# A change to a kernel

A Trainium2 kernel in raw Bass. Each change is traced through the code before it is run; then its result is given, and at the end why.

## The inputs

From the reference program:

~~~python
kernel_name = 'mk_decoder_postln_d1_seqx_r4_54f300'
~~~

The reference program's inputs, by name, type and shape:

~~~text
x: float32 [1, 2048, 256]
ctx_1024: float32 [1, 1601, 256]
L0_attn_wq: float32 [256, 256]
L0_attn_bq: float32 [256]
L0_attn_wk: float32 [256, 256]
L0_attn_bk: float32 [256]
L0_attn_wv: float32 [256, 256]
L0_attn_bv: float32 [256]
L0_attn_wo: float32 [256, 256]
L0_attn_bo: float32 [256]
L0_xattn_learnable_matrix: float32 [256, 256]
L0_ffn_shared_w1: float32 [1024, 256]
L0_ffn_shared_w2: float32 [256, 1024]
L0_ffn_experts_w1: float32 [8, 1024, 256]
L0_ffn_experts_w2: float32 [8, 256, 1024]
L0_ffn_gate_w: float32 [8, 256]
~~~

## The kernel

This version passes the check below. Parts that the changes do not touch are left out, as marked.

~~~python
import numpy as np
import concourse.bass as bass
from concourse import mybir
from contextlib import ExitStack
S = 2048
D = 256
H = 16
DH = D // H
CTX = 1601
HID = 1024
NE = 8
P = 128
DC = D // P
NT = S // P
QB = 512
NQ = S // QB
TPQ = QB // P
HC = HID // P
# ... lines 19 to 21 left out
NX = NE + 1
WE = 2 * DC * HID
WU = NX * WE // H
TB = 2
# ... lines 26 to 31 stand in the diff
MROW = 96
ZROW = SLOTS * DH
NSTACK = 4
# ... lines 35 to 38 left out
VW = 32
# ... lines 40 to 79 left out
def load_stack(sp, qstack, kstack, q_split, k_split, h, slot, signal):
    for s in range(SLOTS):
        for dst, src, half in ((qstack, q_split, s // 2), (kstack, k_split, s % 2)):
            sp.dma_start(dst[s * DH:(s + 1) * DH, slot, :], src[half, bass.ds(h * DH, DH), :]).then_inc(signal, 16)
# ... lines 84 to 86 left out
def decoder_layer(nc, x, xT, ctx_n, ctxT, wq, wk, wv, wo, b_qk, bv, bo, lm, w_all, gT, out):
    f32, f16, bf16, u32 = mybir.dt.float32, mybir.dt.float16, mybir.dt.bfloat16, mybir.dt.uint32
    ALU = mybir.AluOpType
    ACT = mybir.ActivationFunctionType
    X = mybir.AxisListType.X
# ... lines 92 to 111 stand in the diff
            attn = two.enter_context(nc.sbuf_tensor("attn", [P, NT, DH + D], f32))
            with ExitStack() as three:
                bo_rows = three.enter_context(nc.sbuf_tensor("bo_rows", [P, D], f32))
                values = three.enter_context(nc.sbuf_tensor("values", [P, H, NT, VW], f32))
                qstack = three.enter_context(nc.sbuf_tensor("qstack", [P, NSTACK, S], f16))
                kstack = three.enter_context(nc.sbuf_tensor("kstack", [P, NSTACK, S], f16))
# ... lines 118 to 120 left out
                project(nc, f32, f16, ALU, ACT, x, xT, ctx_n, ctxT, wq, wk, wv, wo, b_qk, bv, bo, lm, gT,
                        q_split, k_split, sorted_x, res, wo_split, xm, gate_split, bo_rows, ident32, eps_col,
                        attn, values, qstack, kstack, ident16, hide_keys, partial, X)
# ... lines 124 to 131 stand in the diff
    es = ExitStack()
    with es:
        def sb(name, shape, dt):
            return es.enter_context(nc.sbuf_tensor(name, shape, dt))
        def sem(name):
            return es.enter_context(nc.semaphore(name))
        xT_sb = sb("xT_sb", [P, DC, S], f32)
        x_split = sb("x_split", [P, 2, DC, S], f16)
        w_in = sb("w_in", [P, 4, DC, D], f32)
        w_split = sb("w_split", [P, 3, 2, DC, D], f16)
        g_in = sb("g_in", [P, DC, NE], f32)
        lm_sb = sb("lm_sb", [P, DC, D], f32)
        ctxT_sb = sb("ctxT_sb", [P, DC, CTX], f32)
        ctx_sb = sb("ctx_sb", [P, CT, D], f32)
        t_act = sb("t_act", [P, CT, D], f32)
        b_cols = sb("b_cols", [P, 2, DC], f32)
# ... lines 148 to 154 stand in the diff
        tps = [es.enter_context(nc.psum_tensor(f"tps{i}", [P, D], f32)) for i in range(2)]
        mps = es.enter_context(nc.psum_tensor("mps", [P, DC, D], f32))
        xT_in = [sem(f"xT_in{q}") for q in range(NQ)]
        qk_w_in, vo_w_in, small_in, ctx_in, res_in = sem("qk_w_in"), sem("vo_w_in"), sem("small_in"), sem("ctx_in"), sem("res_in")
        first_stack_in, piece_ready, piece_done = sem("first_stack_in"), sem("piece_ready"), sem("piece_done")
        rows_zeroed, rows_stored = sem("rows_zeroed"), sem("rows_stored")
        pool_zeroed, pool_done, stacks_set = sem("pool_zeroed"), sem("pool_done"), sem("stacks_set")
        hi_done, split_done = sem("hi_done"), sem("split_done")
        qk_ready, qk_copied, qk_hi, qk_lo = sem("qk_ready"), sem("qk_copied"), sem("qk_hi"), sem("qk_lo")
        qk_stored = [sem(f"qk_stored{n}") for n in range(4)]
        bias_scaled = sem("bias_scaled")
        v_ready, v_done = sem("v_ready"), sem("v_done")
        t_ready, t_done, m_ready, m_copied = sem("t_ready"), sem("t_done"), sem("m_ready"), sem("m_copied")
        block = es.enter_context(nc.Block())
        @block.sync
        def _(sp):
# ... lines 171 to 186 left out
                    for half in range(2):
                        sp.dma_start((q_split, k_split)[what][half, c * P:(c + 1) * P, q * QB:(q + 1) * QB],
                                     qk16[:, n, half, :]).then_inc(qk_stored[n], 16)
# ... lines 190 to 200 stand in the diff
            nc.scalar.dma_start(b_cols[:], b_qk).then_inc(small_in, 16)
            nc.scalar.dma_start(g_in[:], gT.rearrange("(c p) n -> p c n", p=P)).then_inc(small_in, 16)
            nc.scalar.dma_start(bo_rows[:], bo.partition_broadcast(P)).then_inc(small_in, 16)
# ... lines 204 to 209 left out
            def first_half_x(q):
                cols = slice(q * QB, (q + 1) * QB)
# ... lines 212 to 226 left out
            nc.scalar.activation(wo_split[:, 0], w_in[:, 3], ACT.Copy).then_inc(hi_done, 1)
            nc.scalar.activation(gate_split[:, 0], g_in[:], ACT.Copy).then_inc(hi_done, 1)
            for t in range(CT):
                n = P if t < CT - 1 else CLAST
                act.wait_ge(t_ready, t + 1)
# ... lines 232 to 238 stand in the diff
            nc.gpsimd.memset(ident16[:], 0.0).then_inc(pool_zeroed, 1)
            nc.gpsimd.memset(hide_keys[:], 0.0).then_inc(pool_zeroed, 1)
            nc.gpsimd.memset(partial[:], NEG * 10.0).then_inc(pool_done, 1)
            pool.wait_ge(pool_zeroed, 4)
            nc.gpsimd.affine_select(out=ident16[:], in_=ident16[:], compare_op=ALU.not_equal, fill=1.0,
                                    base=0, pattern=[[-1, P]], channel_multiplier=1).then_inc(pool_done, 1)
            nc.gpsimd.affine_select(out=hide_keys[:], in_=hide_keys[:], compare_op=ALU.is_ge, fill=NEG,
                                    base=0, pattern=[[-1, P]], channel_multiplier=1).then_inc(pool_done, 1)
            nc.gpsimd.affine_select(out=ident32[:], in_=ident32[:], compare_op=ALU.not_equal, fill=1.0,
                                    base=0, pattern=[[-1, P]], channel_multiplier=1).then_inc(pool_done, 1)
# ... lines 249 to 256 left out
        def _(dve):
            def second_half(lo, hi, whole_, n):
                dve.wait_ge(hi_done, n)
                nc.vector.tensor_tensor(lo, whole_, hi, ALU.subtract).then_inc(split_done, 1)
# ... lines 261 to 265 left out
            for g in range(4 * NQ):
# ... lines 267 to 273 left out
                nc.vector.tensor_tensor(qk16[:, g % 4, 1], qk32[:, g % 2], qk16[:, g % 4, 0],
                                        ALU.subtract).then_inc(qk_lo, 1)
# ... lines 276 to 278 left out
            def take_piece(n):
                dve.wait_ge(piece_ready, n + 1)
                reduce_piece(nc, X, ALU, proj[n % 2], partial, n).then_inc(piece_done, 1)
            for t in range(NT):
                dve.wait_ge(v_ready, t + 1)
                nc.vector.tensor_tensor(values[:, :, t, 0:DH], vps[t % 2][:].rearrange("p (h d) -> p h d", d=DH),
                                        bv_rows[:].rearrange("p (h d) -> p h d", d=DH), ALU.add).then_inc(v_done, 1)
# ... lines 286 to 352 left out
def attend(nc, f32, f16, bf16, ALU, ACT, X, q_split, k_split, w_all, w_split_d, res, bo_rows, ident32, attn, values,
           qstack, kstack, ident16, hide_keys, partial):
    es = ExitStack()
    with es:
        def sb(name, shape, dt):
            return es.enter_context(nc.sbuf_tensor(name, shape, dt))
        def sem(name):
            return es.enter_context(nc.semaphore(name))
# ... lines 361 to 427 left out
        def _(pool):
# ... lines 429 to 436 left out
            nc.gpsimd.affine_select(out=hide_queries[:], in_=hide_queries[:], compare_op=ALU.is_ge, fill=NEG,
                                    base=0, pattern=[[1, P]], channel_multiplier=-1).then_inc(const_done, 1)
            for r in range(P // VW):
                pool.wait_ge(const_zero, 2 + r)
                nc.gpsimd.affine_select(out=fold[:], in_=fold[:], compare_op=ALU.not_equal, fill=1.0,
                                        base=-VW * r, pattern=[[-1, VW]], channel_multiplier=1).then_inc(const_zero, 1)
# ... lines 443 to 457 left out
            for g in range(NQ):
                tiles = slice(g * TPQ, (g + 1) * TPQ)
# ... lines 460 to 468 left out
        def _(act):
            act.wait_ge(const_done, 4)
            for half in range(2):
                for j in range(2):
                    at = (2 * half + j) * QB
# ... lines 474 to 497 left out
        def _(pe):
# ... lines 499 to 512 left out
            def scores_half(h, slot, s, half):
                qb, k0 = QUADS[s]
                pe.wait_ge(exp_done, h * (2 * NQUAD) + (2 * s + half + 1))
                at = 0
# ... lines 517 to 528 left out
            def weigh(h, slot, s, exps):
# ... lines 530 to 537 left out
                for j in range(TPQ):
                    w = half_width[s][j // 2][j % 2]
                    at = j // 2 * 2 * QB + (0 if j % 2 == 0 else half_width[s][j // 2][0])
# ... lines 541 to 583 left out
        def _(dve):
# ... lines 585 to 590 left out
            def norm_block(bank, col, n, qb):
                folded = bank[:, 0:TPQ * VW].rearrange("p (t v) -> p t v", v=VW)
                nc.vector.reciprocal(inv[:, qb], folded[:, :, DH:DH + 1]).then_inc(inv_ready, 1)
                dve.wait_ge(inv_ready, NQ + n)
                nc.vector.tensor_tensor(attn[:, qb * TPQ:(qb + 1) * TPQ, bass.ds(col, DH)], folded[:, :, 0:DH],
                                        inv[:, qb].broadcast_to([P, TPQ, DH]), ALU.mult).then_inc(ring_done, 1)
            nc.vector.memset(inv[:], 1.0).then_inc(inv_ready, NQ)
            for n in range(NEARLY, NPIECE):
                dve.wait_ge(ring_ready, n - NEARLY + 1)
                reduce_piece(nc, X, ALU, ring[n - NEARLY], partial, n).then_inc(ring_done, 1)
# ... lines 601 to 605 left out
            def head(i, j, last):
                h = i + j
                order = RING_OF_LAST if last else RING_OF_HEAD
                for entry, (kind, n) in enumerate(order):
# ... lines 610 to 614 left out
                    if kind == "piece":
                        reduce_piece(nc, X, ALU, bank, partial, n).then_inc(ring_done, 1)
# ... lines 617 to 624 left out
                nc.vector.scalar_tensor_tensor(out=w_out[:, j % 2, 1], in0=w_in[:, j % 2], scalar=WSCALE,
                                               in1=w_out[:, j % 2, 0], op0=ALU.mult, op1=ALU.subtract).then_inc(w_lo, 1)
# ... lines 627 to 629 left out
def address_first(engine, address):
    if not isinstance(address, int):
        engine.to_reg(address)
def turns(engine, head):
    with engine.Fori(0, H // NSTACK - 1) as k:
        for j in range(NSTACK):
# ... lines 636 to 655 stand in the diff
        NI = 3 * NQ
        NM = 2 * NQ
        PADT = NT // 2
# ... lines 659 to 661 left out
        yT = [yT32[:, i].rearrange("p c n -> p (c n)").bitcast(f16).rearrange("p (s c n) -> p s c n", s=2, c=DC)
# ... lines 663 to 668 left out
        shift = sb("shift", [P, 2, TPQ], f32)
        heads = attn[:].rearrange("p t d -> p (t d)")
        def region(first, *shape):
# ... lines 672 to 688 stand in the diff
        chosen = region(at + 2 * NT * NE, 2, NT, NE)
        best = sb("best", [P, 2, NT, 1], f32)
        first = sb("first", [P, NT, 1], f32)
        gap = sb("gap", [P, NT, 1], f32)
        gap_exp = sb("gap_exp", [P, NT, 1], f32)
        den = sb("den", [P, NT, 1], f32)
        before = sb("before", [P, P], f32)
        ones = sb("ones", [P, P], f32)
# ... lines 697 to 702 stand in the diff
        expert_of = sb("expert_of", [P, MAX_TILES], f32)
        xT = mats[:].bitcast(f16).rearrange("p (i s c n) -> p i s c n", i=2, s=2, c=DC)
        hid32 = sb("hid32", [P, 2, QB], f32)
        hid = work[:].bitcast(f16).rearrange("p (i s j n) -> p i s j n", i=2, s=2, j=HC)
        f_stats = sb("f_stats", [P, NT, 6], f32)
        f_mean_var = sb("f_mean_var", [P, NT, 2], f32)
# ... lines 709 to 712 left out
        ops = [es.enter_context(nc.psum_tensor(f"ops{i}", [P, TPQ, D], f32)) for i in range(2)]
        hps = [tps[b // DC][:, b % DC] for b in range(NB)]
        f_tps = [ops[0][:, TPQ // 2 * i:TPQ // 2 * (i + 1)].rearrange("p t d -> p (t d)").rearrange("p (c n) -> p c n", c=DC)
                 for i in range(2)]
# ... lines 717 to 723 stand in the diff
        sd_done, rstd_done, shift_done, ln_done = sem("sd_done"), sem("rstd_done"), sem("shift_done"), sem("ln_done")
# ... lines 725 to 736 stand in the diff
        block = es.enter_context(nc.Block())
        def los(n):
            return n + 1 if n < NQ else n + 1 - NQ
        def shared(n):
            if not isinstance(n, int) or R0 <= n < R1:
                return None
            return n if n < R0 else n - MAX_TILES
        def in_turn(engine, step, first, last, ahead=0):
            start, pairs = R0 + 2, (R1 - ahead - R0 - 2) // 2
            for n in range(first, start):
                step(n, n % 2)
            with engine.Fori(0, pairs) as k:
                for j in range(2):
# ... lines 750 to 757 stand in the diff
            for e in range(NE):
                sp.dma_start(weights[:, :, e * WE:(e + 1) * WE],
                             w_split_d[:, :, e * WE:(e + 1) * WE].rearrange("a p w -> p a w")).then_inc(routed_in, 16)
            for g in range(NT // TPQ):
                sp.wait_ge(scattered[g], 16 * 2 * TPQ)
# ... lines 763 to 784 stand in the diff
            for g in range(EARLY // TPQ):
                sp.wait_ge(early_final, min(TPQ * (g + 1), EARLY - BY_POOL))
                if g == EARLY // TPQ - 1:
# ... lines 788 to 791 left out
            save(EARLY // TPQ)
            sp.wait_ge(stored, 16 * (NT // TPQ))
        @block.gpsimd
        def _(pool):
            for dst, pattern, base in ((downward, [[0, 1], [-1, NE]], NE), (thresholds, [[0, 1], [TW, NT]], 0),
# ... lines 797 to 802 stand in the diff
            nc.gpsimd.memset(ones[:], 1.0).then_inc(consts_ready, 1)
            nc.gpsimd.memset(before[:], 1.0).then_inc(ones_zero, 1)
# ... lines 805 to 827 stand in the diff
                                        ALU.subtract, ALU.mult).then_inc(pool_final, 1)
        @block.scalar
        def _(act):
# ... lines 831 to 836 left out
            def normalise(n):
# ... lines 838 to 841 left out
                nc.scalar.activation(sd[:, n % 2], mean_var[:, n % 2, :, 1], ACT.Sqrt, bias=eps_col[:]).then_inc(sd_done, 1)
# ... lines 843 to 855 left out
            def first_half_x(n, parity):
                act.wait_ge(f_turned, n + 1)
                if not isinstance(n, int) or n >= 2:
                    act.wait_ge(h_ready, n * NB - NB)
                nc.scalar.activation(xT[:, parity, 0], f_tps[parity], ACT.Copy).then_inc(x_hi, 1)
            def activate(n, parity):
                for b in range(NB):
                    act.wait_ge(h_ready, n * NB + (b + 1))
                    if not isinstance(n, int) or n >= 1 or b >= 2:
                        act.wait_ge(hid_lo, n * NB + (b + 1 - 2))
                    nc.scalar.activation(hid32[:, b % 2], hps[b], ACT.Silu, scale=1.0 / WSCALE).then_inc(silu_done, 1)
                    act.wait_ge(silu_done, n * NB + (b + 1))
                    if not isinstance(n, int) or n >= 2:
                        act.wait_ge(y_ready, n - 1)
# ... lines 870 to 885 stand in the diff
                nc.scalar.activation(f_sd[:, first_tile:last_tile], f_mean_var[:, first_tile:last_tile, 1], ACT.Sqrt,
                                     bias=eps_col[:]).then_inc(f_sd_done, 1)
            def last_norm(t, signal):
                nc.scalar.activation(res[:, t], res[:, t], ACT.Identity, bias=f_shift[:, t:t + 1],
                                     scale=f_rstd[:, t:t + 1]).then_inc(signal, 1)
            deviation(0, EARLY)
            act.wait_ge(f_shift_done, 1)
            for t in range(EARLY - BY_POOL):
                last_norm(t, early_final)
            deviation(EARLY, NT)
# ... lines 896 to 899 left out
        def _(pe):
# ... lines 901 to 948 left out
            def turn(n, parity):
                t = shared(n)
                if t is None:
                    pe.wait_ge(rows_in[parity], rows_before(n, parity) + 16)
# ... lines 953 to 964 left out
            def widen(n, parity):
                at = column(n)
                pe.wait_ge(x_lo, n + 1)
                for b in range(NB):
                    if not isinstance(n, int) or n >= 1:
                        pe.wait_ge(silu_done, n * NB + (b + 1 - NB))
                    for j in range(HB):
                        m = 0
                        for k in range(DC):
                            for a, c in products:
                                mm = nc.tensor.matmul(hps[b][:, j * TW:(j + 1) * TW],
                                                      weights[:, a, bass.ds(at + (k * HID + (b * HB + j) * P), P)],
                                                      xT[:, parity, c, k], start=(m == 0), stop=(m == 5))
                                m += 1
                    mm.then_inc(h_ready, 1)
            def narrow(n, parity):
                at = column(n)
                if not isinstance(n, int) or n >= 2:
                    pe.wait_ge(y_done, n - 1)
                for i in range(TB):
                    m = 0
                    for j in range(HC):
                        if i == 0 and j % HB == 0:
                            pe.wait_ge(hid_lo, n * NB + (j // HB + 1))
                        for a, c in products:
                            mm = nc.tensor.matmul(yps[parity][:, i], hid[:, parity, a, j, i * P:(i + 1) * P],
                                                  weights[:, c, bass.ds(at + (WE // 2 + j * D), D)],
                                                  start=(m == 0), stop=(m == 3 * HC - 1))
                            m += 1
                mm.then_inc(y_ready, 1)
            def step(n, parity):
# ... lines 996 to 1005 stand in the diff
            pe.wait_ge(added, NI)
            turn(0, 0)
            turn(1, 1)
            pe.wait_ge(shared_in, 16)
            widen(0, 0)
            rank_tokens()
            in_turn(pe, step, 0, NALL, 2)
        @block.vector
        def _(dve):
            def lo(n):
# ... lines 1016 to 1018 left out
                nc.vector.tensor_tensor(yT[n % 2][:, 1], tps[n % 2][:], yT[n % 2][:, 0], ALU.subtract).then_inc(lo_done, 1)
            def add_residual(n):
# ... lines 1021 to 1025 left out
                nc.vector.tensor_tensor(summed[:, n % 2], ops[n % 2][:], res[:, g * TPQ:(g + 1) * TPQ], ALU.add).then_inc(added, 1)
# ... lines 1027 to 1029 left out
                for t in range(TPQ):
                    nc.vector.bn_stats(stats[:, n % 2, t], summed[:, n % 2, t]).then_inc(stats_done, 1)
                for t in range(TPQ):
                    dve.wait_ge(stats_done, n * TPQ + t + 1)
                    nc.vector.bn_aggr(mean_var[:, n % 2, t], stats[:, n % 2, t]).then_inc(aggr_done, 1)
            def find_scale(n):
                dve.wait_ge(sd_done, n + 1)
                nc.vector.reciprocal(rstd[:, n % 2], sd[:, n % 2]).then_inc(rstd_done, 1)
                dve.wait_ge(rstd_done, n + 1)
                nc.vector.scalar_tensor_tensor(out=shift[:, n % 2], in0=mean_var[:, n % 2, :, 0], scalar=-1.0,
                                               in1=rstd[:, n % 2], op0=ALU.mult, op1=ALU.mult).then_inc(shift_done, 1)
            def choose():
                steps = 0
                def then(instruction):
# ... lines 1044 to 1046 left out
                    dve.wait_ge(chosen_step, steps)
                dve.wait_ge(added, NI)
                dve.wait_ge(consts_ready, CONSTS)
# ... lines 1050 to 1059 left out
            def count_tiles():
                nc.vector.tensor_copy(scan[0][:, PADT:], picked).then_inc(count_step, 1)
                for k in range(4):
                    src, dst = scan[k % 2], scan[(k + 1) % 2]
                    dve.wait_ge(count_step, k + 1)
                    nc.vector.tensor_tensor(dst[:, PADT:], src[:, PADT:], src[:, PADT - 2 ** k:PADT - 2 ** k + NT],
                                            ALU.add).then_inc(count_step, 1)
            def place_tokens():
# ... lines 1068 to 1071 left out
                nc.vector.tensor_reduce(out=tscan[0][:, PADE:], in_=above, axis=X, op=ALU.add).then_inc(place_step, 1)
                for k in range(3):
                    src, dst = tscan[k % 2], tscan[(k + 1) % 2]
                    dve.wait_ge(place_step, 2 + k)
                    nc.vector.tensor_tensor(dst[:, PADE:], src[:, PADE:], src[:, PADE - 2 ** k:PADE - 2 ** k + NE],
                                            ALU.add).then_inc(place_step, 1)
                first_tile = tscan[1][:, PADE - 1:PADE - 1 + NE].rearrange("p (o e) -> p o e", o=1)
                dve.wait_ge(place_step, 5)
                nc.vector.scalar_tensor_tensor(out=place, in0=first_tile.broadcast_to([P, NT, NE]), scalar=float(TW),
                                               in1=rank, op0=ALU.mult, op1=ALU.add).then_inc(place_step, 1)
                dve.wait_ge(place_step, 6)
                for r in range(2):
                    nc.vector.tensor_tensor(chosen[:, r], hot[:, r], place, ALU.mult).then_inc(place_step, 1)
                dve.wait_ge(place_step, 8)
# ... lines 1086 to 1091 stand in the diff
                end_tile = tscan[1][:, PADE:].rearrange("p (o e) -> p o e", o=1)
                nc.vector.tensor_tensor(past[:], tile_no[:].broadcast_to([P, MAX_TILES, NE]),
                                        end_tile.broadcast_to([P, MAX_TILES, NE]), ALU.is_ge).then_inc(columns_step, 1)
                dve.wait_ge(columns_step, 1)
                nc.vector.tensor_reduce(out=expert_of[:], in_=past[:], axis=X, op=ALU.add).then_inc(columns_step, 1)
                dve.wait_ge(columns_step, 2)
                nc.vector.tensor_scalar(column_of[:], expert_of[:], NE - 1.0, float(WE), ALU.min, ALU.mult).then_inc(columns_ready, 1)
            def find_gates():
# ... lines 1100 to 1109 stand in the diff
                dve.wait_ge(product, n + 1)
                if n < NM:
                    add_residual(n)
# ... lines 1113 to 1119 left out
            def second_half_x(n, parity):
                dve.wait_ge(x_hi, n + 1)
                nc.vector.tensor_tensor(xT[:, parity, 1], f_tps[parity], xT[:, parity, 0], ALU.subtract).then_inc(x_lo, 1)
            def second_halves(n, parity):
                for b in range(NB):
                    chunks = slice(b * HB, (b + 1) * HB)
# ... lines 1126 to 1138 stand in the diff
                    nc.vector.tensor_scalar(held[:, tiles], yps[parity], 1.0 / WSCALE, None, ALU.mult).then_inc(y_done, 1)
                    return
                if t < HEAD:
                    dve.wait_ge(scattered[t * TB // TPQ], 16 * 2 * TPQ)
                nc.vector.scalar_tensor_tensor(out=res[:, tiles], in0=yps[parity], scalar=1.0 / WSCALE, in1=res[:, tiles],
                                               op0=ALU.mult, op1=ALU.add).then_inc(y_done, 1)
            def release():
                for g in range(HELD * TB // TPQ):
# ... lines 1147 to 1167 stand in the diff
                nc.vector.reciprocal(f_rstd[:, tiles], f_sd[:, tiles]).then_inc(f_rstd_done, 1)
# ... lines 1169 to 1207 stand in the diff
                nc.vector.tensor_scalar(res[:, t], res[:, t], f_mean_var[:, t, 0:1], f_rstd[:, t:t + 1],
                                        ALU.subtract, ALU.mult).then_inc(dve_final, 1)
def kernel(**inputs):
# ... lines 1211 to 1214 left out
    def lay_out(w1, w2):
        first = w1.reshape(NX, HID, DC, P).transpose(3, 0, 2, 1).reshape(P, NX, WE // 2)
        second = w2.reshape(NX, D, HC, P).transpose(3, 0, 2, 1).reshape(P, NX, WE // 2)
        return np.concatenate([first, second], axis=2).reshape(P, NX * WE)
# ... lines 1219 to 1239 left out
~~~

## The check

Each version is built for the chip and then run in the instruction-level simulator with its race detector on. The run must end, and the outputs must be finite and agree with the reference within bounds. A version can fail by a data race, a semaphore race, a deadlock, NaN or inf, wrong values, a read of memory that it has not written, or a refusal by the build. The simulator fills memory that was never written with NaN and refuses most reads of bytes that still belong to an earlier tile.

## Change 1, to the kernel above

~~~diff
--- before.py
+++ after.py
@@ -26,6 +26,8 @@
 TW = TB * P
 MAX_TILES = 2 * S // TW + NE - 1
 NSLOT = MAX_TILES * TW
+ROW = D + 4
+BEST_SLOT, TOKEN, GATE, GATE_DIFF = range(D, ROW)
 NEG = -1.0e30
 WSCALE = 256.0
 SLOTS = 4
@@ -92,20 +94,20 @@
     q_split = nc.dram_tensor("q_split", (2, D, S), f16).ap()
     k_split = nc.dram_tensor("k_split", (2, D, S), f16).ap()
     w_split_d = nc.dram_tensor("w_split_d", (2, P, NX * WE), f16).ap()
-    sorted_x = nc.dram_tensor("sorted_x", (NSLOT, D), f32).ap()
-    sorted_y = nc.dram_tensor("sorted_y", (NSLOT, D), f32).ap()
+    sorted_x = nc.dram_tensor("sorted_x", (NSLOT, ROW), f32).ap()
+    by_token = nc.dram_tensor("by_token", (2 * S + NSLOT, D), f32).ap()
     whole = ExitStack()
     with whole:
         def keep(name, shape, dt):
             return whole.enter_context(nc.sbuf_tensor(name, shape, dt))
-        res = keep("res", [P, NT, D], f32)
+        rows = keep("rows", [P, NT, ROW], f32)
+        res = rows[:, :, 0:D]
         mats = keep("mats", [P, 2 * DC * D], f32)
         wo_split = mats[:, 0:DC * D].bitcast(f16).rearrange("p (s c n) -> p s c n", s=2, c=DC)
         xm = mats[:, DC * D:].rearrange("p (c n) -> p c n", c=DC)
         gate_split = keep("gate_split", [P, 2, DC, NE], f16)
         ident32 = keep("ident32", [P, P], f32)
         eps_col = keep("eps_col", [P, 1], f32)
-        weight_of = keep("weight_of", [P, NT, 2], f32)
         slot_of = keep("slot_of", [P, 2, NT], u32)
         column_of = keep("column_of", [P, MAX_TILES], u32)
         with ExitStack() as two:
@@ -124,8 +126,8 @@
                 attend(nc, f32, f16, bf16, ALU, ACT, X, q_split, k_split, w_all, w_split_d, res, bo_rows, ident32,
                        attn, values, qstack, kstack, ident16, hide_keys, partial)
             weights = two.enter_context(nc.sbuf_tensor("weights", [P, 2, NX * WE], f16))
-            finish(nc, f32, f16, u32, ALU, ACT, X, res, attn, mats, wo_split, xm, gate_split, ident32, eps_col, w_split_d,
-                   weights, weight_of, slot_of, column_of, sorted_x, sorted_y, out)
+            finish(nc, f32, f16, u32, ALU, ACT, X, rows, res, attn, mats, wo_split, xm, gate_split, ident32, eps_col, w_split_d,
+                   weights, slot_of, column_of, sorted_x, by_token, out)
 def project(nc, f32, f16, ALU, ACT, x, xT, ctx_n, ctxT, wq, wk, wv, wo, b_qk, bv, bo, lm, gT,
             q_split, k_split, sorted_x, res, wo_split, xm, gate_split, bo_rows, ident32, eps_col,
             attn, values, qstack, kstack, ident16, hide_keys, partial, X):
@@ -148,7 +150,8 @@
         bq_scaled = sb("bq_scaled", [P, DC], f32)
         bv_rows = sb("bv_rows", [P, D], f32)
         qk32 = sb("qk32", [P, 2, QB], f32)
-        zero_rows = sb("zero_rows", [P, 1, D], f32)
+        no_token = sb("no_token", [P, 1, ROW], f32)
+        no_number = sb("no_number", [P, NSLOT // P, 1], f32)
         qk16 = sb("qk16", [P, 4, 2, QB], f16)
         proj = [es.enter_context(nc.psum_tensor(f"proj{i}", [P, QB], f32)) for i in range(2)]
         vps = [es.enter_context(nc.psum_tensor(f"vps{i}", [P, D], f32)) for i in range(2)]
@@ -190,11 +193,13 @@
             for n in range(4):
                 sp.wait_ge(qk_stored[n], 16 * 2 * NQ)
             load_stack(sp, qstack, kstack, q_split, k_split, 0, 0, first_stack_in)
-            sp.dma_start(res[:], x.rearrange("(t p) d -> p t d", p=P)).then_inc(res_in, 16)
-            sp.wait_ge(rows_zeroed, 1)
+            sp.dma_start(res, x.rearrange("(t p) d -> p t d", p=P)).then_inc(res_in, 16)
+            sp.wait_ge(rows_zeroed, 2)
             sp.dma_start(sorted_x.rearrange("(t p) d -> p t d", p=P),
-                         zero_rows[:].broadcast_to([P, NSLOT // P, D])).then_inc(rows_stored, 16)
+                         no_token[:].broadcast_to([P, NSLOT // P, ROW])).then_inc(rows_stored, 16)
             sp.wait_ge(rows_stored, 16)
+            sp.dma_start(sorted_x[:, TOKEN:TOKEN + 1].rearrange("(t p) d -> p t d", p=P), no_number[:]).then_inc(rows_stored, 16)
+            sp.wait_ge(rows_stored, 32)
             sp.wait_ge(res_in, 16)
         @block.scalar
         def _(act):
@@ -232,7 +237,9 @@
                 nc.scalar.activation(t_act[0:n, t], tps[t % 2][0:n], ACT.Gelu).then_inc(t_done, 1)
         @block.gpsimd
         def _(pool):
-            nc.gpsimd.memset(zero_rows[:], 0.0).then_inc(rows_zeroed, 1)
+            nc.gpsimd.memset(no_token[:], 0.0).then_inc(rows_zeroed, 1)
+            nc.gpsimd.iota(no_number[:], pattern=[[P, NSLOT // P], [0, 1]], base=S, channel_multiplier=1,
+                           allow_small_or_imprecise_dtypes=True).then_inc(rows_zeroed, 1)
             nc.gpsimd.memset(ident32[:], 0.0).then_inc(pool_zeroed, 1)
             nc.gpsimd.memset(eps_col[:], EPS).then_inc(pool_done, 1)
             nc.gpsimd.memset(values[:, :, :, DH:VW], 0.0).then_inc(pool_zeroed, 1)
@@ -636,20 +643,21 @@
             head(k * NSTACK, j, False)
     for j in range(NSTACK):
         head(H - NSTACK, j, j == NSTACK - 1)
-def finish(nc, f32, f16, u32, ALU, ACT, X, res, attn, mats, wo_split, xm, gate_split, ident32, eps_col, w_split_d,
-           weights, weight_of, slot_of, column_of, sorted_x, sorted_y, out):
+def finish(nc, f32, f16, u32, ALU, ACT, X, rows, res, attn, mats, wo_split, xm, gate_split, ident32, eps_col, w_split_d,
+           weights, slot_of, column_of, sorted_x, by_token, out):
     es = ExitStack()
     with es:
         def sb(name, shape, dt):
             return es.enter_context(nc.sbuf_tensor(name, shape, dt))
         def sem(name):
             return es.enter_context(nc.semaphore(name))
-        HEAD = 5
+        HEAD = 6
         R0, R1 = HEAD, HEAD + MAX_TILES
         NALL = S // TW + MAX_TILES
         HB = QB // TW
         NB = HC // HB
         NG = 4
+        NC = S // TW
         HELD = TPQ // TB
         EARLY = NT - TPQ
         BY_POOL = 3
@@ -672,17 +680,18 @@
             names = "abcd"[:len(shape)]
             return heads[:, first:first + int(np.prod(shape))].rearrange(
                 f"p ({' '.join(names)}) -> p {' '.join(names)}", **dict(zip(names[1:], shape[1:])))
-        gathered = region(0, NG, 2, D)
+        returned = region(0, NG, 2, TB, D)
         held = region(0, HELD * TB, D)
-        x_rows = region(NG * 2 * D, 2, TB, D)
-        y_rows = region(NG * 2 * D + 2 * TB * D, 2, TB, D)
+        XR, YR = 2 * NG * TB * D // 2, 2 * NG * TB * D // 2 + 2 * TB * ROW
+        x_rows = region(XR, 2, TB, ROW)
+        y_rows = region(YR, 2, TB, D)
         at = HELD * TB * D
         logits = region(at, NT, NE)
         key = region(at + NT * NE, NT, NE)
         hot = region(at + 2 * NT * NE, 2, NT, NE)
         picked = region(at + 4 * NT * NE, NT, NE)
         scan = [region(at + 5 * NT * NE + i * (PADT + NT) * NE, PADT + NT, NE) for i in range(2)]
-        at = NG * 2 * D + 2 * TB * D
+        at = YR
         rest = region(at, NT, NE)
         above = region(at, NE, NT)
         place = region(at + NT * NE, NT, NE)
@@ -697,6 +706,11 @@
         downward = sb("downward", [P, 1, NE], f32)
         thresholds = sb("thresholds", [P, 1, NT], f32)
         tile_no = sb("tile_no", [P, MAX_TILES, 1], f32)
+        own_slot = sb("own_slot", [P, MAX_TILES, TB], f32)
+        second = sb("second", [P, 2, TB], f32)
+        extra = sb("extra", [P, 2, TB], f32)
+        gate = sb("gate", [P, 2, TB, 1], f32)
+        dest = sb("dest", [P, 2, TB], u32)
         tscan = [sb(f"tscan{i}", [P, PADE + NE], f32) for i in range(2)]
         slot32 = sb("slot32", [P, 2, NT], f32)
         past = sb("past", [P, MAX_TILES, NE], f32)
@@ -717,7 +731,7 @@
         yps = [ops[1][:, TPQ // 2 * i:TPQ // 2 * (i + 1)] for i in range(2)]
         rank = ops[1][:, TPQ // 2, 0:NT * NE].rearrange("p (t e) -> p t e", e=NE)
         total = ops[1][:, TPQ // 2, NT * NE:NT * NE + NE].rearrange("p (e o) -> p e o", o=1)
-        CONSTS = 9
+        CONSTS = 11
         shared_in, routed_in = sem("shared_in"), sem("routed_in")
         turned, hi_done, lo_done = sem("turned"), sem("hi_done"), sem("lo_done")
         product, added, stats_done, aggr_done = sem("product"), sem("added"), sem("stats_done"), sem("aggr_done")
@@ -725,12 +739,14 @@
         ones_zero, consts_ready = sem("ones_zero"), sem("consts_ready")
         chosen_step, count_step, counts_ready, place_step = sem("chosen_step"), sem("count_step"), sem("counts_ready"), sem("place_step")
         slots_ready, columns_step, columns_ready = sem("slots_ready"), sem("columns_step"), sem("columns_ready")
+        found_step = sem("found_step")
         gap_found, gap_exp_done, gates_step = sem("gap_found"), sem("gap_exp_done"), sem("gates_step")
-        scattered, gathered_in = [sem(f"scattered{g}") for g in range(NT // TPQ)], [sem(f"gathered_in{g}") for g in range(NG)]
+        scattered, returned_in = [sem(f"scattered{g}") for g in range(NT // TPQ)], [sem(f"returned_in{g}") for g in range(NG)]
         rows_in, rows_out = [sem(f"rows_in{i}") for i in range(2)], [sem(f"rows_out{i}") for i in range(2)]
         f_turned, x_hi, x_lo = sem("f_turned"), sem("x_hi"), sem("x_lo")
         h_ready, silu_done, hid_hi, hid_lo = sem("h_ready"), sem("silu_done"), sem("hid_hi"), sem("hid_lo")
-        y_ready, y_done, released, combined = sem("y_ready"), sem("y_done"), sem("released"), sem("combined")
+        y_ready, y_done, released, pair_added, half_combined, combined = (
+            sem("y_ready"), sem("y_done"), sem("released"), sem("pair_added"), sem("half_combined"), sem("combined"))
         f_stats_done, f_aggr_done, f_sd_done, f_rstd_done, f_shift_done = (
             sem("f_stats_done"), sem("f_aggr_done"), sem("f_sd_done"), sem("f_rstd_done"), sem("f_shift_done"))
         early_final, pool_final, late_final, dve_final, stored = sem("early_final"), sem("pool_final"), sem("late_final"), sem("dve_final"), sem("stored")
@@ -750,8 +766,8 @@
                     step(k * 2 + (start + j), (start + j) % 2)
             for n in range(start + 2 * pairs, last):
                 step(n, n % 2)
-        def rows_before(n, parity):
-            return (n - R0 - (n - R0) % 2) * 8 if isinstance(n, int) else (n - (R0 + (parity - R0) % 2)) * 8
+        def rows_before(n, parity, per=16):
+            return (n - R0 - (n - R0) % 2) * (per // 2) if isinstance(n, int) else (n - (R0 + (parity - R0) % 2)) * (per // 2)
         @block.sync
         def _(sp):
             sp.dma_start(weights[:, :, NE * WE:], w_split_d[:, :, NE * WE:].rearrange("a p w -> p a w")).then_inc(shared_in, 16)
@@ -763,22 +779,25 @@
             def load(n, parity):
                 sp.dma_start(x_rows[:, parity],
                              sorted_x[bass.ds((n - R0) * TW, TW), :].rearrange("(t p) d -> p t d", p=P)).then_inc(rows_in[parity], 16)
-            def store(n, parity):
-                address_first(sp, (n - R0) * TW * D * 4)
-                sp.wait_ge(y_done, n + 1)
-                sp.dma_start(sorted_y[bass.ds((n - R0) * TW, TW), :].rearrange("(t p) d -> p t d", p=P),
-                             y_rows[:, parity]).then_inc(rows_out[parity], 16)
             for n in (R0, R0 + 1):
                 load(n, n % 2)
             def both(n, parity):
                 if not isinstance(n, int) or n + 2 < R1:
-                    address_first(sp, (n + 2 - R0) * TW * D * 4)
+                    address_first(sp, (n + 2 - R0) * TW * ROW * 4)
                     sp.wait_ge(f_turned, n + 1)
+                    sp.wait_ge(found_step, (n - R0) * 4 + 4)
                     load(n + 2, parity)
-                if not isinstance(n, int) or n > R0:
-                    store(n - 1, 1 - parity)
             in_turn(sp, both, R0, R1, 2)
-            store(R1 - 1, (R1 - 1) % 2)
+            for i in range(2):
+                sp.wait_ge(rows_out[i], 16 * TB * len(range(R0 + (i - R0) % 2, R1, 2)))
+            sp.wait_ge(released, HELD * TB)
+            for c in range(NC):
+                if c >= NG:
+                    sp.wait_ge(combined, c - NG + 1)
+                for r in range(2):
+                    sp.dma_start(returned[:, c % NG, r],
+                                 by_token[r * S + c * TW:r * S + (c + 1) * TW, :].rearrange("(t p) d -> p t d", p=P)
+                                 ).then_inc(returned_in[c % NG], 16)
             def save(g):
                 tiles = slice(g * TPQ, (g + 1) * TPQ)
                 sp.dma_start(out[g * QB:(g + 1) * QB, :].rearrange("(t p) d -> p t d", p=P), res[:, tiles]).then_inc(stored, 16)
@@ -797,6 +816,10 @@
                                        (tile_no, [[1, MAX_TILES], [0, 1]], 0)):
                 nc.gpsimd.iota(dst[:], pattern=pattern, base=base, channel_multiplier=0,
                                allow_small_or_imprecise_dtypes=True).then_inc(consts_ready, 1)
+            nc.gpsimd.iota(own_slot[:], pattern=[[TW, MAX_TILES], [P, TB]], base=0, channel_multiplier=1,
+                           allow_small_or_imprecise_dtypes=True).then_inc(consts_ready, 1)
+            nc.gpsimd.iota(rows[:, :, TOKEN:TOKEN + 1], pattern=[[P, NT], [0, 1]], base=0, channel_multiplier=1,
+                           allow_small_or_imprecise_dtypes=True).then_inc(consts_ready, 1)
             pool.wait_ge(turned, NQ)
             for dst in (*scan, *tscan):
                 nc.gpsimd.memset(dst[:] if dst in tscan else dst, 0.0).then_inc(consts_ready, 1)
@@ -805,23 +828,25 @@
             pool.wait_ge(ones_zero, 1)
             nc.gpsimd.affine_select(out=before[:], in_=before[:], compare_op=ALU.is_gt, fill=0.0,
                                     base=0, pattern=[[1, P]], channel_multiplier=-1).then_inc(consts_ready, 1)
-            pool.wait_ge(slots_ready, 1)
+            pool.wait_ge(slots_ready, 2)
+            pool.wait_ge(gates_step, 4)
             pool.wait_ge(ln_done, NM)
             for t in range(NT):
                 for r in range(2):
                     nc.gpsimd.indirect_dma_start(
                         out=sorted_x, out_offset=bass.IndirectOffsetOnAxis(ap=slot_of[:, r, t:t + 1], axis=0),
-                        in_=res[:, t], in_offset=None).then_inc(scattered[t // TPQ], 16)
-            for i in range(2):
-                pool.wait_ge(rows_out[i], 16 * len(range(R0 + (i - R0) % 2, R1, 2)))
-            pool.wait_ge(released, HELD * TB)
-            for t in range(NT):
-                if t >= NG:
-                    pool.wait_ge(combined, 2 * (t - NG + 1))
-                for r in range(2):
+                        in_=rows[:, t], in_offset=None).then_inc(scattered[t // TPQ], 16)
+            def give_back(n, parity):
+                pool.wait_ge(y_done, n + 1)
+                for i in range(TB):
                     nc.gpsimd.indirect_dma_start(
-                        out=gathered[:, t % NG, r], out_offset=None, in_=sorted_y,
-                        in_offset=bass.IndirectOffsetOnAxis(ap=slot_of[:, r, t:t + 1], axis=0)).then_inc(gathered_in[t % NG], 16)
+                        out=by_token, out_offset=bass.IndirectOffsetOnAxis(ap=dest[:, parity, i:i + 1], axis=0),
+                        in_=y_rows[:, parity, i], in_offset=None).then_inc(rows_out[parity], 16)
+            in_turn(pool, give_back, R0, R1)
+            for c in range(0, NC, 2):
+                pool.wait_ge(returned_in[c % NG], 32 * (c // NG + 1))
+                nc.gpsimd.tensor_tensor(returned[:, c % NG, 0], returned[:, c % NG, 0], returned[:, c % NG, 1],
+                                        ALU.add).then_inc(pair_added, 1)
             pool.wait_ge(f_shift_done, 1)
             for t in range(EARLY - BY_POOL, EARLY):
                 nc.gpsimd.tensor_scalar(res[:, t], res[:, t], f_mean_var[:, t, 0:1], f_rstd[:, t:t + 1],
@@ -870,16 +895,15 @@
                     nc.scalar.activation(hid[:, parity, 0, b * HB:(b + 1) * HB], hid32[:, b % 2].rearrange("p (j n) -> p j n", n=TW),
                                          ACT.Copy).then_inc(hid_hi, 1)
             def step(n, parity):
+                if not isinstance(n, int) or n + 1 < NALL:
+                    activate(n + 1, 1 - parity)
                 if not isinstance(n, int) or n + 2 < NALL:
                     first_half_x(n + 2, parity)
-                if not isinstance(n, int) or n + 1 < NALL:
-                    activate(n + 1, 1 - parity)
-                if isinstance(n, int) and n == 2:
-                    act.wait_ge(gap_found, 1)
-                    nc.scalar.activation(gap_exp[:], gap[:], ACT.Exp).then_inc(gap_exp_done, 1)
             first_half_x(0, 0)
             first_half_x(1, 1)
             activate(0, 0)
+            act.wait_ge(gap_found, 1)
+            nc.scalar.activation(gap_exp[:], gap[:], ACT.Exp).then_inc(gap_exp_done, 1)
             in_turn(act, step, 0, NALL)
             def deviation(first_tile, last_tile):
                 act.wait_ge(f_aggr_done, last_tile)
@@ -996,10 +1020,10 @@
                 if isinstance(n, int) and n + 1 == R0:
                     pe.wait_ge(routed_in, 16 * NE)
                     pe.wait_ge(columns_ready, 1)
+                if not isinstance(n, int) or n + 1 < NALL:
+                    widen(n + 1, 1 - parity)
                 if not isinstance(n, int) or n + 2 < NALL:
                     turn(n + 2, parity)
-                if not isinstance(n, int) or n + 1 < NALL:
-                    widen(n + 1, 1 - parity)
                 if isinstance(n, int) and n == 1:
                     pe.wait_ge(place_step, 6)
                 narrow(n, parity)
@@ -1086,6 +1110,7 @@
                 nc.vector.tensor_reduce(out=slot32[:], in_=chosen, axis=X, op=ALU.add).then_inc(place_step, 1)
                 dve.wait_ge(place_step, 9)
                 nc.vector.tensor_copy(slot_of[:], slot32[:]).then_inc(slots_ready, 1)
+                nc.vector.tensor_copy(rows[:, :, BEST_SLOT], slot32[:, 0]).then_inc(slots_ready, 1)
             def find_gap():
                 nc.vector.tensor_tensor(gap[:], best[:, 1], best[:, 0], ALU.subtract).then_inc(gap_found, 1)
             def find_columns():
@@ -1100,10 +1125,12 @@
                 dve.wait_ge(gap_exp_done, 1)
                 nc.vector.tensor_scalar(den[:], gap_exp[:], 1.0, WSCALE, ALU.add, ALU.mult).then_inc(gates_step, 1)
                 dve.wait_ge(gates_step, 1)
-                nc.vector.reciprocal(weight_of[:, :, 0:1], den[:]).then_inc(gates_step, 1)
+                nc.vector.reciprocal(rows[:, :, GATE:GATE + 1], den[:]).then_inc(gates_step, 1)
                 dve.wait_ge(gates_step, 2)
-                nc.vector.tensor_tensor(weight_of[:, :, 1:2], weight_of[:, :, 0:1], gap_exp[:], ALU.mult).then_inc(gates_step, 1)
+                nc.vector.tensor_tensor(den[:], rows[:, :, GATE:GATE + 1], gap_exp[:], ALU.mult).then_inc(gates_step, 1)
                 dve.wait_ge(gates_step, 3)
+                nc.vector.tensor_tensor(rows[:, :, GATE_DIFF:GATE_DIFF + 1], den[:], rows[:, :, GATE:GATE + 1],
+                                        ALU.subtract).then_inc(gates_step, 1)
             lo(0)
             lo(1)
             for n in range(NI):
@@ -1126,13 +1153,28 @@
                     dve.wait_ge(hid_hi, n * NB + (b + 1))
                     nc.vector.tensor_tensor(hid[:, parity, 1, chunks], hid32[:, b % 2].rearrange("p (j n) -> p j n", n=TW),
                                             hid[:, parity, 0, chunks], ALU.subtract).then_inc(hid_lo, 1)
+            def find_rows(n, parity):
+                steps = (n - R0) * 4
+                if not isinstance(n, int) or n >= R0 + 2:
+                    dve.wait_ge(rows_out[parity], rows_before(n, parity, 16 * TB))
+                nc.vector.tensor_tensor(second[:, parity], x_rows[:, parity, :, BEST_SLOT],
+                                        own_slot[:, bass.ds(n - R0, 1)].rearrange("p o t -> p (o t)"),
+                                        ALU.not_equal).then_inc(found_step, 1)
+                dve.wait_ge(found_step, steps + 1)
+                nc.vector.scalar_tensor_tensor(out=dest[:, parity], in0=second[:, parity], scalar=float(S),
+                                               in1=x_rows[:, parity, :, TOKEN], op0=ALU.mult, op1=ALU.add).then_inc(found_step, 1)
+                nc.vector.tensor_tensor(extra[:, parity], second[:, parity], x_rows[:, parity, :, GATE_DIFF],
+                                        ALU.mult).then_inc(found_step, 1)
+                dve.wait_ge(found_step, steps + 3)
+                nc.vector.tensor_tensor(gate[:, parity, :, 0], extra[:, parity], x_rows[:, parity, :, GATE],
+                                        ALU.add).then_inc(found_step, 1)
             def take(n, parity):
                 t = shared(n)
                 dve.wait_ge(y_ready, n + 1)
                 if t is None:
-                    if not isinstance(n, int) or n >= R0 + 2:
-                        dve.wait_ge(rows_out[parity], rows_before(n, parity))
-                    nc.vector.tensor_copy(y_rows[:, parity], yps[parity]).then_inc(y_done, 1)
+                    dve.wait_ge(found_step, (n - R0) * 4 + 4)
+                    nc.vector.tensor_tensor(y_rows[:, parity], yps[parity], gate[:, parity].broadcast_to([P, TB, D]),
+                                            ALU.mult).then_inc(y_done, 1)
                     return
                 tiles = slice(t * TB, (t + 1) * TB)
                 if t < HELD:
@@ -1147,21 +1189,29 @@
                     dve.wait_ge(scattered[g], 16 * 2 * TPQ)
                 dve.wait_ge(y_done, HELD)
                 nc.vector.tensor_tensor(res[:, 0:HELD * TB], res[:, 0:HELD * TB], held, ALU.add).then_inc(released, HELD * TB)
-            def combine(t):
-                dve.wait_ge(gathered_in[t % NG], 32 * (t // NG + 1))
-                if t < HELD * TB:
+            def combine(c):
+                tiles = slice(c * TB, (c + 1) * TB)
+                if c % 2 == 0:
+                    dve.wait_ge(pair_added, c // 2 + 1)
+                    parts = (0,)
+                else:
+                    dve.wait_ge(returned_in[c % NG], 32 * (c // NG + 1))
+                    parts = (1, 0)
+                if c < HELD:
                     dve.wait_ge(released, HELD * TB)
                 else:
-                    dve.wait_ge(y_done, t // TB + 1 if t < HEAD * TB else t // TB + MAX_TILES + 1)
-                for r in range(2):
-                    if r:
-                        dve.wait_ge(combined, 2 * t + 1)
-                    nc.vector.scalar_tensor_tensor(out=res[:, t], in0=gathered[:, t % NG, r], scalar=weight_of[:, t, r:r + 1],
-                                                   in1=res[:, t], op0=ALU.mult, op1=ALU.add).then_inc(combined, 1)
-                dve.wait_ge(combined, 2 * t + 2)
-                nc.vector.bn_stats(f_stats[:, t], res[:, t]).then_inc(f_stats_done, 1)
-                dve.wait_ge(f_stats_done, t + 1)
-                nc.vector.bn_aggr(f_mean_var[:, t], f_stats[:, t]).then_inc(f_aggr_done, 1)
+                    dve.wait_ge(y_done, c + 1 if c < HEAD else c + MAX_TILES + 1)
+                for r in parts:
+                    if r == 0 and len(parts) == 2:
+                        dve.wait_ge(half_combined, c // 2 + 1)
+                    nc.vector.tensor_tensor(res[:, tiles], res[:, tiles], returned[:, c % NG, r],
+                                            ALU.add).then_inc(half_combined if r else combined, 1)
+                dve.wait_ge(combined, c + 1)
+                for t in range(c * TB, (c + 1) * TB):
+                    nc.vector.bn_stats(f_stats[:, t], res[:, t]).then_inc(f_stats_done, 1)
+                for t in range(c * TB, (c + 1) * TB):
+                    dve.wait_ge(f_stats_done, t + 1)
+                    nc.vector.bn_aggr(f_mean_var[:, t], f_stats[:, t]).then_inc(f_aggr_done, 1)
             def last_scale(part, first_tile, last_tile):
                 tiles = slice(first_tile, last_tile)
                 dve.wait_ge(f_sd_done, part)
@@ -1169,39 +1219,42 @@
                 dve.wait_ge(f_rstd_done, part)
                 nc.vector.scalar_tensor_tensor(out=f_shift[:, tiles], in0=f_mean_var[:, tiles, 0], scalar=-1.0,
                                                in1=f_rstd[:, tiles], op0=ALU.mult, op1=ALU.mult).then_inc(f_shift_done, 1)
-            combined_in = {R1: (0, 1), R1 + 1: (2, 3, 4, 5, 6, 7)}
             def step(n, parity):
+                if not isinstance(n, int) or n + 1 < NALL:
+                    second_halves(n + 1, 1 - parity)
+                if not isinstance(n, int) or R0 <= n + 1 < R1:
+                    find_rows(n + 1, 1 - parity)
                 if not isinstance(n, int) or n + 2 < NALL:
                     second_half_x(n + 2, parity)
-                if not isinstance(n, int) or n + 1 < NALL:
-                    second_halves(n + 1, 1 - parity)
                 if not isinstance(n, int):
                     take(n, parity)
                     return
+                if n == NALL - 2:
+                    combine(0)
+                    combine(1)
                 if n == NALL - 1:
-                    for t in range(8, EARLY):
-                        combine(t)
+                    combine(4)
+                    combine(5)
                     last_scale(1, 0, EARLY)
-                    for t in range(EARLY, NT - TB):
-                        combine(t)
+                    combine(6)
                 take(n, parity)
                 if n == 1:
-                    find_gap()
                     find_columns()
                 if n == 3:
-                    find_gates()
                     release()
-                for t in combined_in.get(n, ()):
-                    combine(t)
+                if n == NALL - 2:
+                    combine(2)
+                    combine(3)
             second_half_x(0, 0)
             second_half_x(1, 1)
             choose()
+            find_gap()
             count_tiles()
             second_halves(0, 0)
             place_tokens()
+            find_gates()
             in_turn(dve, step, 0, NALL)
-            for t in range(NT - TB, NT):
-                combine(t)
+            combine(NC - 1)
             last_scale(2, EARLY, NT)
             dve.wait_ge(f_shift_done, 2)
             for t in range(EARLY + TPQ // 2, NT):
~~~

### Trace

1. Hunks in order.
 - Constants: ROW = 260, four extra columns 256..259.
 - DRAM: `sorted_x` becomes (5888, 260); `by_token` (9984, 256) replaces `sorted_y`.
 - SBUF: `rows` [P,16,260] with `res` a view of it; `weight_of` is gone.
 - Project: `no_token`, `no_number`, a second store into `sorted_x`, `rows_zeroed` 2, `rows_stored` 32.
 - Finish setup: HEAD 6, NC 8, regions `returned`, `x_rows`, `y_rows`, `at`; new `own_slot`, `second`, `extra`, `gate`, `dest`; CONSTS 11; semaphores `found_step`, `returned_in`, `pair_added`, `half_combined`; `rows_before` gains `per`.
 - SP: `store` removed, `found_step` wait added, `returned` loads added.
 - Pool: two iotas, 260-wide scatter, `give_back`, pair adds.
 - ACT, PE: step bodies reordered, Exp moved earlier.
 - DVE: `BEST_SLOT` copy, gates into `rows`, `find_rows`, new `take`, `combine` by pairs of tiles, new schedule.

2. Sizes. NT=16, TW=256, MAX_TILES=23, R0=6, R1=29, NALL=31, NB=4, EARLY=12, HELD=2. `rows` grows 256 B per partition and `weight_of` frees 128 B; `no_token` and `no_number` add 16+184 B. Finish adds 184+64 B. Growth is small and the total cannot be formed.

3. Regions in `attn`, 4352 floats. `returned` is 0..4096; XR=2048; YR=2048+1040=3088; `y_rows` ends at 4112. Scratch from 1024: logits 1152, key 1280, hot 1536, picked 1664, two scans of 192 each end at 2048, exactly XR. From YR: rest/above 3216, place 3344, chosen 3600. All fit, and those last ones share bytes with `y_rows`, first written by take(6), long after `place_tokens` on the same queue with its `place_step` waits.

4. Project stores. Does the TOKEN column race with the zero store? `sp.wait_ge(rows_stored, 16)` stands between, and 32 is awaited after. The sources are covered by `rows_zeroed` 2, one each from memset and iota. Shapes are [P,46,260] and [P,46,1]. `pool_zeroed` still gets its four: ident32, values, ident16, hide_keys.

5. CONSTS: three iotas, own_slot, TOKEN iota, four memsets, ones, before = 11. It matches. The scatter reads TOKEN, written by Pool itself. Program order alone would not do between Pool and a DMA; `slots_ready` 2 comes from DVE after `dve.wait_ge(consts_ready, CONSTS)`, so completion is covered.

6. Scatter inputs. BEST_SLOT is covered by `slots_ready` 2, and both gate columns by `gates_step` 4: den, reciprocal, product into den, difference. Reusing `den` as output follows `wait_ge(gates_step, 2)`, after the reciprocal read it. The difference reads den after 3. Res columns are covered by `ln_done` 8. The TOKEN iota writes columns interleaved with res columns that other engines use; the bytes are disjoint.

7. Start-up cycle? DVE `find_gates` waits `gap_exp_done`; ACT reaches Exp after activate(0), which needs `hid_lo` from `second_halves(0, 0)`, placed before `find_gates`. `find_gap` precedes too. Its read of `best` follows `choose`, whose `then` waits on `chosen_step`; the body is partly left out. PE runs widen(0) and rank_tokens before its steps, none waiting on the gates. No cycle.

8. Reordered step. PE: widen(n+1), turn(n+2), narrow(n). ACT: activate(n+1), first_half_x(n+2). DVE: second_halves(n+1), find_rows(n+1), second_half_x(n+2), take(n). widen(n+1) needs `x_lo` n+2, given in DVE step n-1. activate(n+1) needs `y_ready` n, from narrow(n-1). turn(6) in PE step 4 needs the scatters, which need only pre-loop DVE work. first_half_x(n+2) needs `h_ready` 4(n+1), given by widen(n). All three orders agree. Part of turn's body is left out.

9. find_rows read of `x_rows`: DVE has no `rows_in` wait. second_halves(n+1) waits `hid_hi` of tile n+1, which follows widen(n+1) and so turn(n+1), which waited `rows_in`. The load is ordered. Overwriting: load(n+2) waits `f_turned` n+1 and `found_step` 4(n-R0)+4; n=6 gives 4, n=7 gives 8, n=26 gives 84. find_rows(n) sits in DVE step n-1, so turn(n+2) is not starved.

10. `rows_out` counts. Two DMAs of 16 per tile: per=32. n=8: 2·16=32; n=9: (3-1)·16=32; in the loop n=27, parity 1: (27-7)·16=320, ten tiles; n=28: 22·16=352, eleven earlier even tiles. Correct. This wait protects `dest`, `gate`, and later `y_rows`, whose own wait left `take`. `rows_in` keeps factor 8. SP's final waits are 384 (12 tiles) and 352 (11).

11. Loops. DVE's Fori covers 8..27, so find_rows(n+1) reaches 28, below R1. PE and SP with ahead=2 cover 8..25; SP's n=26 loads 28. Pool covers 6,7, loop 8..27, tail 28. The `y_done` waits n+1 match one increment per take.

12. Values. own_slot = 256·tile+128·i+p, the row order of the load. A best copy gives second=0 and row token; the other gives 2048+token with gate g1+(g2-g1). WSCALE is divided in den. Empty slots: BEST_SLOT 0, so second=1 and row 2048+(2048+slot), at most 9983, in bounds and unique. Would slot 0 collide with row 2048 if empty? The first non-empty expert starts at tile 0, rank 0, so slot 0 is filled. All 4096 rows are written once; empty gates are 0, so no NaN.

13. Operands: `dest` u32 from fp32 ALU values under 2^24 is exact, and the Trainium skill's VectorE page gives that limit. `take` reads one PSUM input plus SBUF gate [P,2,1] broadcast. Pool's add is SBUF only.

14. `returned`. Do slots 2 and 3 overwrite live `x_rows`/`y_rows`? SP waits all `rows_out`, after every DVE find_rows and PE turn, and `released` for held. Slot reuse: c=4 waits `combined` 1; combine(0) waited `pair_added` 1, so Pool's read of half 1 is done. c=5,6,7 wait 2,3,4. `returned_in` totals are 32 then 64, each awaited as the full sum, as the DMA page of the Trainium skill requires.

15. Tail. Step 29: combine 0,1 need give_back(28), which needs `y_done` 29 from step 28. Then take(29), combine 2,3. Step 30: combine 4 and 5 bring `f_aggr_done` to 12; ACT has finished activate(30), because second_halves(30) ran in step 29, so `last_scale` proceeds. combine(6) waits `y_done` 6+24=30, already given by take(29). combine(7) waits 31 after take(30). Pool c=6 needs SP c=6, needing `combined` 3: available. `half_combined` is 1,2,3,4 for odd c. No cycle.

16. Res hazards. take(5) waits `scattered[2]` for tiles 10,11; takes 29 and 30 follow SP's wait on all groups through `rows_in`. release precedes combines 0 and 1.

17. Weighing: no fault found. The riskiest new access is find_rows reading `x_rows` without its own DMA wait, closed by `dve.wait_ge(hid_hi, n * NB + (b + 1))`; next is `returned` over `x_rows`, closed by the `rows_out` totals. What remains is hidden lines using `res` as a view. The forecast is a pass.

Verdict before the run: it passes the check (chance of passing: 84 in 100).

### Result

The version was refused by the build.

~~~text
ValueError: Your last dimension for sorted_x ap.ap=[[260, 128], [33280, 46]] isn't contiguous! This results in O(n) DMAs for 1 element each. Fix or silence with `dma_start(..., allow_slow_non_contiguous=True)` or `with nc.allow_non_contiguous_dma(reason=...)`, which add [1, 1] padding
  line 1290, in kernel: decoder_layer(nc, out=out, **args)
  line 123, in decoder_layer: project(nc, f32, f16, ALU, ACT, x, xT, ctx_n, ctxT, wq, wk, wv, wo, b_qk, bv, bo, lm, gT,
  line 172, in project: @block.sync
  line 201, in _: sp.dma_start(sorted_x[:, TOKEN:TOKEN + 1].rearrange("(t p) d -> p t d", p=P), no_number[:]).then_inc(rows_stored, 16)
~~~

## Trying a fix

The message names the access pattern of the `sorted_x` side: `[[260, 128], [33280, 46]]`. Its 260 is ROW between partitions, and 33280 is 128 * 260 between the 46 blocks of rows. `sorted_x[:, TOKEN:TOKEN + 1]` has one column, so no unit-step dimension is left and every element is moved alone. The change added this store; step 4 of the trace weighed only its order and shapes. One repair is to store a contiguous run of columns without silencing the refusal. BEST_SLOT and TOKEN adjoin, and one `iota` can put S + slot in both. An empty slot's BEST_SLOT then never equals its own slot, so `second` is still 1, `dest` is unchanged and both gate columns stay zero. Two columns need less SBUF than four. The other printed DMAs of the change move whole rows of ROW or D elements.

~~~diff
--- before.py
+++ after.py
@@ -152,5 +152,5 @@
         qk32 = sb("qk32", [P, 2, QB], f32)
         no_token = sb("no_token", [P, 1, ROW], f32)
-        no_number = sb("no_number", [P, NSLOT // P, 1], f32)
+        no_number = sb("no_number", [P, NSLOT // P, 2], f32)
         qk16 = sb("qk16", [P, 4, 2, QB], f16)
         proj = [es.enter_context(nc.psum_tensor(f"proj{i}", [P, QB], f32)) for i in range(2)]
@@ -199,5 +199,5 @@
                          no_token[:].broadcast_to([P, NSLOT // P, ROW])).then_inc(rows_stored, 16)
             sp.wait_ge(rows_stored, 16)
-            sp.dma_start(sorted_x[:, TOKEN:TOKEN + 1].rearrange("(t p) d -> p t d", p=P), no_number[:]).then_inc(rows_stored, 16)
+            sp.dma_start(sorted_x[:, BEST_SLOT:TOKEN + 1].rearrange("(t p) d -> p t d", p=P), no_number[:]).then_inc(rows_stored, 16)
             sp.wait_ge(rows_stored, 32)
             sp.wait_ge(res_in, 16)
@@ -239,5 +239,5 @@
         def _(pool):
             nc.gpsimd.memset(no_token[:], 0.0).then_inc(rows_zeroed, 1)
-            nc.gpsimd.iota(no_number[:], pattern=[[P, NSLOT // P], [0, 1]], base=S, channel_multiplier=1,
+            nc.gpsimd.iota(no_number[:], pattern=[[P, NSLOT // P], [0, 2]], base=S, channel_multiplier=1,
                            allow_small_or_imprecise_dtypes=True).then_inc(rows_zeroed, 1)
             nc.gpsimd.memset(ident32[:], 0.0).then_inc(pool_zeroed, 1)
~~~

The DRAM side gains a last dimension of two adjoining elements with step 1, so the refusal has no ground. Semaphore counts stay at 2 and 32, and the zero store still precedes this one. `no_number` grows from 184 to 368 bytes per partition; the SBUF total rests on left-out lines, but the growth is small. The larger risk is that the refusal came early, before the rest of the large change was built or run. A pass is somewhat likelier than not. Chance of passing: 68 in 100.

The patched version passed the check.

The run confirms that a last dimension of two adjoining elements is accepted and that the rest of the change passes; the patched version was not run on a chip. The patch cures the refusal without an override, yet the store still has 128 × 46 = 5888 short runs, as many as the refused one, now of eight bytes instead of four. The patch meets the builder's rule but does not make the runs fewer. It gives up 184 bytes per partition. Storing whole numbered rows would be another place, at 46 × 260 × 4 = 47840 bytes per partition.

## Why change 1 failed

In a raw Bass kernel like this one the builder refuses a DMA whose last dimension is not contiguous unless the call or its context allows it. The message states this rule; the Trainium skill's page on DMA gives its ground, that a strided last dimension lowers to one descriptor per element. Before the change the plain store that first filled `sorted_x` took whole rows of D elements from `zero_rows`, so its last dimension had unit step.

On a chip. The build refuses this version, so no program exists and nothing reaches a chip.

The trace in hindsight. Step 4 visited the failing line. What it says of semaphore order and "Shapes are [P,46,260] and [P,46,1]" holds, but it stopped there. Matching shapes do not prove a legal DMA; the strides of the DRAM side were never written down.

The printed code held the strides: rows of `ROW` = 260, a slice of one column, and a call with no allowance for it.

Step 13 checked operands only for `dest`, `take` and Pool's add, and passed over the new DMA patterns. Step 17 then named `find_rows` reading `x_rows` as the riskiest access, though the column store was new in kind. Its forecast of a pass was false, and so was its claim that what remained lay in hidden lines: the refused line is printed.

In the patched version step 12's "BEST_SLOT 0" for empty slots no longer holds: the column carries 2048 + slot, which still gives `second` = 1. The recounted `CONSTS` = 11, the `rows_out` values and the 9983 bound hold.

To carry over. When a change adds or alters a DMA that touches a single column or a strided slice of a wider DRAM tensor, write out the [step, count] pairs of the DRAM side with size-1 dimensions dropped, and check that the last step is 1 or that the call or its context explicitly allows a non-contiguous pattern.
